# Pacing of the row scatters on the GpSimd queue in the spread stage

A Trainium2 kernel in raw Bass, reviewed for correctness before it was run.

## The reference

~~~python
import numpy as np
import jax
import jax.numpy as jnp
def _softmax(x, axis=-1):
    return jax.nn.softmax(x, axis=axis)
def _gelu(x):
    return jax.nn.gelu(x, approximate=True)
def _silu(x):
    return jax.nn.silu(x)
def _sigmoid(x):
    return jax.nn.sigmoid(x)
def _layernorm(x, axis=-1, eps=1e-05):
    m = jnp.mean(x, axis=axis, keepdims=True)
    v = jnp.var(x, axis=axis, keepdims=True)
    return (x - m) / jnp.sqrt(v + eps)
def _scatter_add(tgt, idx, src, axis=0):
    return tgt.at[idx].add(src)
def _segment_sum(src, seg, n):
    return jax.ops.segment_sum(src, seg, n)
kernel_name = 'mk_gnn_resnorm_d2_gnn_r8_538fb1'
def setup_inputs(seed: int=0):
    np.random.seed(seed)
    _w = jnp.asarray
    def _rec_inputs():
        import jax
        import jax.numpy as jnp
        _gk = jax.random.key(seed)
        x = -0.0005121 + 1.001 * jax.random.normal(jax.random.fold_in(_gk, 1), (6250, 64), jnp.float32)
        _s = jax.random.randint(jax.random.fold_in(_gk, 2), (100000,), 0, 6250, jnp.int32)
        _d = jax.random.randint(jax.random.fold_in(_gk, 3), (100000,), 0, 6250, jnp.int32)
        _loop = jnp.arange(6250, dtype=jnp.int32)
        src = jnp.concatenate([_s, _d, _loop])
        dst = jnp.concatenate([_d, _s, _loop])
        _o = jnp.argsort(dst, stable=True)
        src = src[_o]
        dst = dst[_o]
        edge_attr_64 = -5.3897e-05 + 0.999841 * jax.random.normal(jax.random.fold_in(_gk, 11), (206250, 64), jnp.float32)
        return (x, src, dst, edge_attr_64)
    x, src, dst, edge_attr_64 = _rec_inputs()
    def _L0_gnn_setup():
        import jax, jax.numpy as jnp
        import numpy as np
        N_NODES = 6250
        N_EDGES = 50000
        DIM = 64
        HEADS = 4
        BN_EPS = 1e-05
        def glorot(key, shape, fan_in, fan_out):
            std = np.sqrt(6.0 / (fan_in + fan_out))
            return jax.random.uniform(key, shape, jnp.float32, -std, std)
        def segment_softmax(a, seg, num_segments):
            m = jax.ops.segment_max(a, seg, num_segments=num_segments)
            e = jnp.exp(a - m[seg])
            s = jax.ops.segment_sum(e, seg, num_segments=num_segments)
            return e / (s[seg] + 1e-16)
        key = jax.random.key(seed)
        ks = jax.random.split(key, 6)
        x = jax.random.normal(ks[0], (N_NODES, DIM), jnp.float32)
        edge_attr = jax.random.normal(ks[1], (N_EDGES, DIM), jnp.float32)
        edge_index = jax.random.randint(ks[2], (2, N_EDGES), 0, N_NODES, jnp.int64)
        W = glorot(ks[3], (2 * DIM, HEADS * DIM), 2 * DIM, HEADS * DIM)
        att = glorot(ks[4], (1, HEADS, 2 * DIM), 2 * DIM, 1)
        bias = jnp.zeros((DIM,), jnp.float32)
        bn_gamma = jnp.ones((HEADS,), jnp.float32)
        bn_beta = jnp.zeros((HEADS,), jnp.float32)
        return {'x': x, 'edge_attr': edge_attr, 'W': W, 'att': att, 'bias': bias, 'bn_gamma': bn_gamma, 'bn_beta': bn_beta, 'edge_index': edge_index}
    _L0_gnn_all = _L0_gnn_setup()
    _L0_gnn_in = {k: v for k, v in _L0_gnn_all.items() if k in ('W', 'att', 'bias', 'bn_gamma', 'bn_beta')}
    del _L0_gnn_all
    def _L1_gnn_setup():
        import jax, jax.numpy as jnp
        import numpy as np
        N_NODES = 12500
        def gcn_conv(x, src, dst, W, b):
            n = x.shape[0]
            h = x @ W
            ones = jnp.ones(src.shape[0], dtype=x.dtype)
            deg = jax.ops.segment_sum(ones, dst, num_segments=n)
            dinv = jnp.where(deg > 0, jax.lax.rsqrt(deg), 0.0)
            norm = dinv[src] * dinv[dst]
            msgs = h[src] * norm[:, None]
            out = jax.ops.segment_sum(msgs, dst, num_segments=n)
            return out + b
        key = jax.random.key(seed)
        ks = jax.random.split(key, 4)
        d = 64
        n_edges = 156250
        x = jax.random.normal(ks[0], (N_NODES, d), dtype=jnp.float32)
        edge_index = jax.random.randint(ks[1], (2, n_edges), 0, N_NODES, dtype=jnp.int64)
        W1 = jax.random.normal(ks[2], (d, d), dtype=jnp.float32) / np.sqrt(d)
        b1 = jnp.zeros((d,), dtype=jnp.float32)
        W2 = jax.random.normal(ks[3], (d, d), dtype=jnp.float32) / np.sqrt(d)
        b2 = jnp.zeros((d,), dtype=jnp.float32)
        return {'x': x, 'edge_index': edge_index, 'W1': W1, 'b1': b1, 'W2': W2, 'b2': b2}
    _L1_gnn_all = _L1_gnn_setup()
    _L1_gnn_in = {k: v for k, v in _L1_gnn_all.items() if k in ('W1', 'b1', 'W2', 'b2')}
    del _L1_gnn_all
    return {'x': x, 'src': src, 'dst': dst, 'edge_attr_64': edge_attr_64, 'L0_gnn_W': _L0_gnn_in['W'], 'L0_gnn_att': _L0_gnn_in['att'], 'L0_gnn_bias': _L0_gnn_in['bias'], 'L0_gnn_bn_gamma': _L0_gnn_in['bn_gamma'], 'L0_gnn_bn_beta': _L0_gnn_in['bn_beta'], 'L1_gnn_W1': _L1_gnn_in['W1'], 'L1_gnn_b1': _L1_gnn_in['b1'], 'L1_gnn_W2': _L1_gnn_in['W2'], 'L1_gnn_b2': _L1_gnn_in['b2']}
def reference(x, src, dst, edge_attr_64, L0_gnn_W, L0_gnn_att, L0_gnn_bias, L0_gnn_bn_gamma, L0_gnn_bn_beta, L1_gnn_W1, L1_gnn_b1, L1_gnn_W2, L1_gnn_b2):
    import jax
    import jax.numpy as jnp
    def _L0_gnn_ref(x, edge_attr, W, att, bias, bn_gamma, bn_beta, edge_index):
        import jax, jax.numpy as jnp
        import numpy as np
        N_NODES = 6250
        N_EDGES = 50000
        DIM = 64
        HEADS = 4
        BN_EPS = 1e-05
        def glorot(key, shape, fan_in, fan_out):
            std = np.sqrt(6.0 / (fan_in + fan_out))
            return jax.random.uniform(key, shape, jnp.float32, -std, std)
        def segment_softmax(a, seg, num_segments):
            m = jax.ops.segment_max(a, seg, num_segments=num_segments)
            e = jnp.exp(a - m[seg])
            s = jax.ops.segment_sum(e, seg, num_segments=num_segments)
            return e / (s[seg] + 1e-16)
        act = jax.nn.softplus
        i, j = (edge_index[0], edge_index[1])
        x_i = x[i]
        x_j = x[j]
        out_i = act(jnp.concatenate([x_i, edge_attr], -1) @ W).reshape(-1, HEADS, DIM)
        out_j = act(jnp.concatenate([x_j, edge_attr], -1) @ W).reshape(-1, HEADS, DIM)
        alpha = act((jnp.concatenate([out_i, out_j], -1) * att).sum(-1))
        mu = alpha.mean(0)
        var = alpha.var(0)
        alpha = (alpha - mu) * jax.lax.rsqrt(var + BN_EPS) * bn_gamma + bn_beta
        alpha = act(alpha)
        alpha = segment_softmax(alpha, i, N_NODES)
        msg = out_j * alpha[:, :, None]
        aggr = jax.ops.segment_sum(msg, i, num_segments=N_NODES)
        out = aggr.mean(1) + bias
        return out
    def _L1_gnn_ref(x, edge_index, W1, b1, W2, b2):
        import jax, jax.numpy as jnp
        import numpy as np
        N_NODES = 12500
        def gcn_conv(x, src, dst, W, b):
            n = x.shape[0]
            h = x @ W
            ones = jnp.ones(src.shape[0], dtype=x.dtype)
            deg = jax.ops.segment_sum(ones, dst, num_segments=n)
            dinv = jnp.where(deg > 0, jax.lax.rsqrt(deg), 0.0)
            norm = dinv[src] * dinv[dst]
            msgs = h[src] * norm[:, None]
            out = jax.ops.segment_sum(msgs, dst, num_segments=n)
            return out + b
        n = x.shape[0]
        loop = jnp.arange(n, dtype=edge_index.dtype)
        src = jnp.concatenate([edge_index[0], loop])
        dst = jnp.concatenate([edge_index[1], loop])
        h = gcn_conv(x, src, dst, W1, b1)
        h = gcn_conv(h, src, dst, W2, b2)
        return jax.nn.relu(h)
    edge_index = jnp.stack([src, dst])
    x = _layernorm(x + _L0_gnn_ref(x, edge_attr_64, L0_gnn_W, L0_gnn_att, L0_gnn_bias, L0_gnn_bn_gamma, L0_gnn_bn_beta, edge_index), axis=-1)
    x = _layernorm(x + _L1_gnn_ref(x, edge_index, L1_gnn_W1, L1_gnn_b1, L1_gnn_W2, L1_gnn_b2), axis=-1)
    return x
_drawn_inputs = setup_inputs
def setup_inputs(seed=0):
    import zlib
    import numpy as np
    out = dict(_drawn_inputs(seed))
    spreads = {'L0_gnn_bias': (0.0, 0.1),
     'L0_gnn_bn_gamma': (1.0, 0.6),
     'L0_gnn_bn_beta': (0.0, 0.8),
     'L1_gnn_b1': (0.0, 0.1),
     'L1_gnn_b2': (0.0, 0.1)}
    factors = {}
    for name, (base, spread) in spreads.items():
        noise = np.random.default_rng([zlib.crc32(name.encode()), seed]).standard_normal(out[name].shape)
        drawn = base * np.exp(spread * noise) if base else spread * noise
        out[name] = jnp.asarray(drawn.astype(out[name].dtype))
    for name, factor in factors.items():
        out[name] = (out[name] * factor).astype(out[name].dtype)
    return out
~~~

## The kernel before

This version passed the check below.

Parts that the change does not touch are left out, as marked.

~~~python
import concourse.bass as bass
from concourse import mybir
from contextlib import ExitStack
fp32 = mybir.dt.float32
bf16 = mybir.dt.bfloat16
i32 = mybir.dt.int32
ALU = mybir.AluOpType
ACT = mybir.ActivationFunctionType
AX = mybir.AxisListType
P = 128
D = 64
H = 4
C = H * D
K = 8
UT = 2
BU = 6
PRE = 3
BC = 7
GD = 8
GB = P // GD
GT = 3
REL = 12
WIN = 42
PARTS = 3
RW = C + D + 2
NR_BUF = 4
GQ = GB // NR_BUF
CODE = 1024
EXACT = 256
RANGE = 60.0
fp16 = mybir.dt.float16
CAP_SP = 20.0
EXP_CAP = 4.0e8
BN_EPS = 1e-5
LN_EPS = 1e-5
# ... lines 36 to 102 left out
def gnn_kernel(nc, x, src, dst, ea, W, att, bias, gamma, beta, W1, b1, W2, b2, out):
    z = Sizes(x.shape[0], src.shape[0])
    NB, HB = z.NB, z.HB
# ... lines 106 to 111 left out
    def sb(ctx, name, shape, dt):
        return ctx.enter_context(nc.sbuf_tensor(own(name), shape, dt))
    def ps(ctx, name, shape, dt):
        return ctx.enter_context(nc.psum_tensor(own(name), shape, dt))
    def sem(ctx, name):
# ... lines 117 to 119 left out
        stages[ctx].append(nc.alloc_semaphore(own(name)))
# ... lines 121 to 124 left out
    with top:
        m = {"x_in": x}
        m["rows"] = [nc.dram_tensor(f"rows{h}", (P * n, RW), fp32).ap() for h, n in enumerate(z.TTR)]
        m["rows_d"] = nc.dram_tensor("rows_d", (P * z.TTD, 2), fp32).ap()
        m["ptab"] = nc.dram_tensor("ptab", (HB * P * PARTS, C), bf16).ap()
        m["dlow"] = nc.dram_tensor("dlow", (P, z.NG * K), bf16).ap()
        m["blk"] = nc.dram_tensor("blk", (3, P * z.UC), i32).ap()
        m["pairs"] = nc.dram_tensor("pairs", (z.NG * P * K + GT * P, 2), fp32).ap()
        m["adj"] = nc.dram_tensor("adj", (NB, P, NB * P), bf16).ap()
        m["gtab"] = [nc.dram_tensor(f"gtab{n}", (NB * P, D), fp32).ap() for n in range(2)]
# ... lines 135 to 199 left out
def key_stage(nc, z, m, sb, ps, sem, x, src, dst):
    NB, HB, NG, T = z.NB, z.HB, z.NG, z.NG * K
# ... lines 202 to 506 left out
def tally_stage(nc, z, m, sb, ps, sem):
    HB, NG = z.HB, z.NG
# ... lines 509 to 521 left out
        oh_ready = [sem(ctx, f"oht_ready{j}") for j in range(2)]
        oh_used = [sem(ctx, f"oht_used{j}") for j in range(2)]
        block = ctx.enter_context(nc.Block())
        @block.sync
        def _(eng):
            eng.wait_ge(blk_ready, 1)
            eng.dma_start(m["blk"][2:3, :].rearrange("n (p c) -> p (n c)", c=z.UC), blki[:, :]).then_inc(blk_out, 16)
            eng.wait_ge(blk_out, 16)
            eng.dma_start(m["blkS"][0:1, 1, 0:z.NUD], m["blk"][2:3, 0:z.NUD]).then_inc(blk_out, 16)
            eng.wait_ge(blk_out, 32)
        @block.gpsimd
        def _(eng):
            eng.iota(uidx[:, :], [[1, z.UC]], base=0, channel_multiplier=z.UC,
                     allow_small_or_imprecise_dtypes=True).then_inc(made, 1)
        @block.vector
        def _(eng):
            c = Count()
            def done(ins):
                ins.then_inc(v, c.up() and 1)
                eng.wait_ge(v, c.n)
            def one_hots(i):
                for j in range(2):
                    wait(eng, oh_used[j], i)
                    eng.tensor_tensor(oh[j][:, :].rearrange("p (k h) -> p k h", h=HB),
                                      m["io50"][:, None, :].to_broadcast([P, K, HB]),
                                      m["hi_dst"][:, span((2 * i + j) * K, K)][:, :, None].to_broadcast([P, K, HB]),
                                      ALU.is_equal).then_inc(oh_ready[j], 1)
            rounds(eng, NG // 2, one_hots)
            eng.wait_ge(counted, 1)
            done(eng.tensor_reduce(cnt[:, :], psc[:, 0:K * HB].rearrange("p (k h) -> p h k", h=HB), AX.X, ALU.add))
            done(eng.tensor_scalar(cnti[:, :], cnt[:, :], float(P * UT - 1), None, ALU.add))
            done(eng.tensor_scalar(cnti[:, :], cnti[:, :], 8, None, ALU.arith_shift_right))
            done(eng.tensor_copy(uni[:, :], cnti[:, :]))
            done(eng.tensor_tensor_scan(incl[:, :], m["onesf"][:, 0:HB], uni[:, :], 0.0, ALU.mult, ALU.add))
            done(eng.tensor_tensor(cnt[:, :], incl[:, :], uni[:, :], ALU.subtract))
            done(eng.tensor_scalar(m["base"][:, 2, :], cnt[:, :], float(P * UT), None, ALU.mult))
            eng.wait_ge(made, 1)
            done(eng.tensor_tensor(cmp[:, :, :], uidx[:, :, None].to_broadcast([P, z.UC, HB]),
                                   incl[:, None, :].to_broadcast([P, z.UC, HB]), ALU.is_ge))
            done(eng.tensor_reduce(blkf[:, :], cmp[:, :, :], AX.X, ALU.add))
            eng.tensor_scalar(blki[:, :], blkf[:, :], float(z.NB), None, ALU.min).then_inc(blk_ready, 1)
        @block.tensor
        def _(eng):
            def counts(i, first=False, last=False):
                for j in range(2):
                    eng.wait_ge(oh_ready[j], i + 1)
                    eng.matmul(psc[:, 0:K * HB], m["onesb"][:, :], oh[j][:, :], start=(first and j == 0),
                               stop=(last and j == 1), skip_group_check=True).then_inc(oh_used[j], 1)
            counts(0, first=True)
            with eng.Fori(1, NG // 2 - 1) as i:
                counts(i)
            counts(NG // 2 - 1, last=True)
            eng.wait_ge(oh_used[1], NG // 2)
            eng.sem_inc(counted, 1)
def spread_stage(nc, z, m, sb, ps, sem, ea):
    NB, HB, NG = z.NB, z.HB, z.NG
    PW = PARTS * WIN
    LO, DST = C + D, C + D + 1
    with ExitStack() as ctx:
        rows = [sb(ctx, f"rowS{s}", [P, K, RW], fp32) for s in range(NR_BUF)]
        idx = [sb(ctx, f"idx{s}", [P, K], i32) for s in range(NR_BUF)]
        oh = [sb(ctx, f"ohr{j}", [P, K + 1, HB], bf16) for j in range(2)]
        ranks = sb(ctx, "ranks", [P, K, HB], fp32)
        posf = sb(ctx, "posf", [P, K], fp32)
        posi = sb(ctx, "posi", [P, K], i32)
        lane = sb(ctx, "lane", [P, K], i32)
        tile = sb(ctx, "tile", [P, K], i32)
        eaS = [sb(ctx, f"eaS{j}", [P, K, D], fp32) for j in range(2)]
        eaT = [sb(ctx, f"eaT{j}", [P, K // 2, P], fp32) for j in range(2)]
        low = [sb(ctx, f"low{j}", [P, K * P], bf16) for j in range(2)]
        ohT = [sb(ctx, f"ohT{j}", [P, P, K], bf16) for j in range(2)]
        win = [sb(ctx, f"win{j}", [P, C], bf16) for j in range(2)]
        lg = [sb(ctx, f"lgS{h}", [P, 2, 2 * C], fp32) for h in range(2)]
        pair = [sb(ctx, f"pairS{q}", [P, GT, 2], fp32) for q in range(GQ)]
        code = [sb(ctx, f"code{r}", [P, GT], fp32) for r in range(2)]
        one_s = [sb(ctx, f"one_s{r}", [P, GT, P], bf16) for r in range(2)]
        one_c = [sb(ctx, f"one_c{r}", [P, GT, z.GC], bf16) for r in range(2)]
        cnts = [sb(ctx, f"cnts{u}", [P, NB, GB, GD], bf16) for u in range(2)]
        turned = ps(ctx, "turnedS", [P, K // 2, P], fp32)
        pre = [ps(ctx, f"preS{h}", [P, 2, 2 * C], fp32) for h in range(2)]
        psr = ps(ctx, "psr", [P, 512], fp32)
        psa = [ps(ctx, f"psa{r}", [P, 512], fp32) for r in range(2)]
        cleared, v, begun = sem(ctx, "ohpad"), sem(ctx, "v_spread"), sem(ctx, "scatter_begun")
        ea_in = [sem(ctx, f"ea_in{j}") for j in range(2)]
        ea_kept = sem(ctx, "ea_kept")
        sent = [sem(ctx, f"sent{s}") for s in range(NR_BUF)]
        low_in = [sem(ctx, f"low_in{j}") for j in range(2)]
        win_in = [sem(ctx, f"win_in{j}") for j in range(2)]
        pair_in, cols_made, built, copied = ([sem(ctx, f"{n}{q}") for q in range(GQ)] for n in (
            "pair_in", "cols_made", "built", "copied"))
        oh_ready, ohT_made, ranked, summed, idx_ready, turned_ready, evacuated = (sem(ctx, n) for n in (
            "oh_ready", "ohT_made", "ranked", "summed", "idx_ready", "turned_ready", "evacuated"))
        pre_ready, exp_done, out_ready = ([sem(ctx, f"{n}S{h}") for h in range(2)] for n in (
            "pre_ready", "exp_done", "out_ready"))
        code_ready = sem(ctx, "code_ready")
        deg_ready = sem(ctx, "deg_ready")
        stored = [sem(ctx, f"adj_stored{u}") for u in range(2)]
        block = ctx.enter_context(nc.Block())
        full, tail = z.rem // K, z.rem % K
        ea_g = ea[0:(NG - 1) * P * K, :].rearrange("(g p k) d -> g p k d", p=P, k=K)
        last = ea[(NG - 1) * P * K:z.E, :]
        low_g = m["dlow"].rearrange("p t -> (p t)").rearrange("(g o e) -> g o e", o=1, e=P * K)
        def step(b, s):
            return NR_BUF * b + s
        def later(b, s, d):
            return b + (s + d) // NR_BUF, (s + d) % NR_BUF
        def ea_landed(b, s):
            t = step(b, s)
            short = isinstance(t, int) and t == NG - 1 and full
            return (turns(b, s) + 1) * 16 + (16 if short else 0)
        def exists(b, s):
            return not isinstance(b, int) or step(b, s) < NG
        def dense(b):
            return not isinstance(b, int) or b < NB
        def turns(b, s):
            return NR_BUF // 2 * b + s // 2
        def closes(b, s):
            return s == 1 and (not isinstance(b, int) or 0 < b <= NB)
        def by_half(eng, emit):
            cut = z.groups[0] // NR_BUF
            rounds(eng, cut, lambda b: emit(b, 0))
            rounds(eng, NB, lambda b: emit(b, 1), cut)
        def after(eng, emit):
            for t in range(NR_BUF * NB, NG):
                emit(t // NR_BUF, t % NR_BUF)
        @block.sync
        def _(eng):
            def load_ea(b, s):
                t = step(b, s)
                j = s % 2
                wait(eng, turned_ready, t - 1)
                wait(eng, ea_kept, t - 1)
                to = eaS[j][:, :, :]
                if isinstance(t, int) and t == NG - 1:
                    if full:
                        eng.dma_start(to[0:full, :, :], last[0:full * K, :].rearrange("(p k) d -> p k d", k=K))\
                           .then_inc(ea_in[j], 16)
                    eng.dma_start(to[full:full + 1, 0:tail, :],
                                  last[full * K:, :].rearrange("(p k) d -> p k d", p=1)).then_inc(ea_in[j], 16)
                else:
                    a = ea_g[t] if isinstance(t, int) else ea_g[bass.ds(t, 1)].rearrange("o p k d -> (o p) k d")
                    eng.dma_start(to, a).then_inc(ea_in[j], 16)
            def load_low(b, s):
                j = s % 2
                t = step(b, s)
                wait(eng, ohT_made, t - 1)
                a = low_g[t] if isinstance(t, int) else low_g[bass.ds(t, 1)].rearrange("a o e -> (a o) e")
                eng.dma_start(low[j][0:PW, :], a.to_broadcast([PW, P * K])).then_inc(low_in[j], 16)
            def load_window(b, s):
                j = s % 2
                t = step(b, s)
                d = eng.value_load(m["dst"][0:1, span(t * K, 1)], min_val=0, max_val=z.N - 1)
                wait(eng, pre_ready[1], t - 1)
                eng.dma_start(win[j][0:PW, :], m["ptab"][bass.ds(d * PARTS, PW), :]).then_inc(win_in[j], 16)
            def load_pairs(b, s, q):
                t = step(b, s)
                e = eng.value_load(m["startS"][0:1, span(t * GQ + q, 1)], min_val=0, max_val=NG * P * K)
                wait(eng, cols_made[q], t)
                eng.dma_start(pair[q][:, :, :].rearrange("p k c -> p (k c)"),
                              m["pairs"][bass.ds(e, GT * P), :].rearrange("(p k) c -> p (k c)", k=GT))\
                   .then_inc(pair_in[q], 16)
            def body(b, s):
                near, two = later(b, s, 1), later(b, s, 2)
                if exists(*two):
                    load_ea(*two)
                    load_low(*two)
                more = dense(near[0])
                if more:
                    load_pairs(*near, 0)
                    load_pairs(*near, 1)
                if exists(*two):
                    load_window(*two)
                if more:
                    load_pairs(*near, 2)
                    load_pairs(*near, 3)
            def blocks(b):
                for s in range(NR_BUF):
                    body(b, s)
            for s in range(2):
                load_ea(0, s)
                load_low(0, s)
                load_window(0, s)
            for q in range(GQ):
                load_pairs(0, 0, q)
            rounds(eng, NB, blocks)
            after(eng, body)
        @block.gpsimd
        def _(eng):
            def scatter(b, s, h=1):
                t = step(b, s)
                eng.wait_ge(ea_kept, t + 1)
                eng.wait_ge(idx_ready, t + 1)
                for part in range(2):
                    eng.wait_ge(out_ready[part], t + 1)
                    eng.sem_inc(begun, 1)
                    for k in range(part * K // 2, (part + 1) * K // 2):
                        eng.indirect_dma_start(
                            out=m["rows"][h], out_offset=bass.IndirectOffsetOnAxis(ap=idx[s][:, k:k + 1], axis=0),
                            in_=rows[s][:, k, :], in_offset=None).then_inc(sent[s], 16)
                    if part == 0:
                        eng.wait_ge(sent[s], b * 16 * K + 16 * K // 2)
            def blocks(b, h):
                for s in range(NR_BUF):
                    scatter(b, s, h)
            by_half(eng, blocks)
            after(eng, scatter)
            for s in range(NR_BUF):
                eng.wait_ge(sent[s], (NG + NR_BUF - 1 - s) // NR_BUF * 16 * K)
        @block.vector
        def _(eng):
            steps = 6
            def hots(b, s):
                j = s % 2
                t = step(b, s)
                wait(eng, ranked, t - 1)
                eng.tensor_tensor(
                    oh[j][:, 0:K, :], m["io50"][:, None, :].to_broadcast([P, K, HB]),
                    m["hi_src"][:, span(t * K, K)][:, :, None].to_broadcast([P, K, HB]),
                    ALU.is_equal).then_inc(oh_ready, 1)
            def windows(b, s):
                j = s % 2
                t = step(b, s)
                eng.wait_ge(low_in[j], (turns(b, s) + 1) * 16)
                wait(eng, pre_ready[1], t - 1)
                eng.tensor_scalar(ohT[j][0:PW, :, :].rearrange("p l k -> p (l k)"), low[j][0:PW, :],
                                  m["wsc"][0:PW, span(t, 1)], None, ALU.is_equal).then_inc(ohT_made, 1)
            def rank(b, s, h, between):
                t = step(b, s)
                j = s % 2
                count = Count()
                def own(ins, k):
                    ins.then_inc(v, count.up() and 1)
                    between(k)
                    eng.wait_ge(v, t * steps + count.n)
                wait(eng, sent[s], b * 16 * K)
                eng.tensor_copy(rows[s][:, :, LO], m["nlo"][:, span(t * K, K)])
                eng.tensor_copy(rows[s][:, :, DST].bitcast(i32), m["dst"][:, span(t * K, K)])
                eng.wait_ge(ranked, t + 1)
                own(eng.tensor_tensor(
                    ranks[:, :, :], psr[:, 0:K * HB].rearrange("p (k h) -> p k h", h=HB),
                    m["base"][:, h, None, :].to_broadcast([P, K, HB]), ALU.add), 0)
                if closes(b, s):
                    eng.wait_ge(deg_ready, b)
                    eng.tensor_copy(m["deg"][:, span(b - 1, 1)], psr[:, (K + 1) * HB:(K + 1) * HB + 1])
                eng.tensor_tensor(m["base"][:, h, :], m["base"][:, h, :],
                                  psr[:, K * HB:(K + 1) * HB], ALU.add).then_inc(summed, 1)
                own(eng.tensor_tensor(ranks[:, :, :], ranks[:, :, :], oh[j][:, 0:K, :], ALU.mult), 1)
                own(eng.tensor_reduce(posf[:, :], ranks[:, :, :], AX.X, ALU.add), 2)
                own(eng.tensor_copy(posi[:, :], posf[:, :]), 3)
                eng.tensor_scalar(lane[:, :], posi[:, :], P - 1, None, ALU.bitwise_and).then_inc(v, count.up() and 1)
                own(eng.tensor_scalar(tile[:, :], posi[:, :], 7, None, ALU.arith_shift_right), 4)
                assert count.n == steps
                eng.scalar_tensor_tensor(idx[s][:, :], lane[:, :], float(z.TTR[h]), tile[:, :], ALU.mult, ALU.add)\
                   .then_inc(idx_ready, 1)
            def codes(b, s, q):
                t = step(b, s)
                r = q % 2
                eng.wait_ge(pair_in[q], (t + 1) * 16)
                o, c = before(t, q, 2, GQ)
                wait(eng, built[o], c)
                eng.tensor_scalar(code[r][:, :], pair[q][:, :, 1], m["codes"][:, span(t * GQ + q, 1)], None,
                                  ALU.subtract).then_inc(code_ready, 1)
            def column(b, s, q, k):
                t = step(b, s)
                r = q % 2
                if k == 0:
                    eng.wait_ge(code_ready, t * GQ + q + 1)
                eng.tensor_scalar(one_c[r][:, k, :], m["ioc"][:, :], code[r][:, k:k + 1], None, ALU.is_equal)
                ins = eng.tensor_scalar(one_s[r][:, k, :], m["io128b"][:, :], pair[q][:, k, 0:1], 0.0, ALU.add,
                                        ALU.is_equal)
                if k == GT - 1:
                    ins.then_inc(cols_made[q], 1)
            def adj(b, s, q):
                codes(b, s, q)
                for k in range(GT):
                    column(b, s, q, k)
            def body(b, s, h=1):
                nxt = later(b, s, 1)
                def between(k):
                    if dense(b):
                        if k == 0:
                            codes(b, s, 1)
                        elif k < 4:
                            column(b, s, 1, k - 1)
                        else:
                            codes(b, s, 2)
                rank(b, s, h, between)
                if dense(b):
                    for k in range(GT):
                        column(b, s, 2, k)
                if exists(*nxt):
                    hots(*nxt)
                    windows(*nxt)
                if dense(b):
                    adj(b, s, 3)
                if dense(nxt[0]):
                    adj(*nxt, 0)
            def blocks(b, h):
                for s in range(NR_BUF):
                    body(b, s, h)
            for j in range(2):
                eng.memset(oh[j][:, K, :], 0.0).then_inc(cleared, 1)
            hots(0, 0)
            windows(0, 0)
            adj(0, 0, 0)
            by_half(eng, blocks)
            after(eng, body)
        @block.scalar
        def _(eng):
            def keep(b, s, q, u):
                t = step(b, s)
                r = q % 2
                if s == 0 and q == 0:
                    if isinstance(b, int):
                        wait(eng, stored[u], b // 2 * 16)
                    else:
                        eng.wait_ge(stored[u], (b - u) * 8)
                    wait(eng, deg_ready, b - 1)
                eng.wait_ge(built[q], t + 1)
                eng.activation(cnts[u][:, :, GQ * s + q, :], psa[r][:, 0:z.GC].rearrange("p (t d) -> p t d", d=GD),
                               ACT.Copy).then_inc(copied[q], 1)
            def softplus(b, s, h):
                t = step(b, s)
                eng.wait_ge(pre_ready[h], t + 1)
                wait(eng, out_ready[h], t)
                eng.activation(lg[h][:, :, :], pre[h][:, :, :], ACT.Exp,
                               accum_out=m["exps"][:, span(2 * t + h, 1)]).then_inc(exp_done[h], 1)
                eng.wait_ge(exp_done[h], t + 1)
                eng.activation(rows[s][:, 4 * h:4 * h + 4, 0:C].rearrange("p (a q) c -> p q a c", q=2),
                               lg[h][:, :, :].rearrange("p q (a c) -> p q a c", c=C), ACT.Ln,
                               bias=1.0).then_inc(out_ready[h], 1)
            def evacuate(b, s):
                t = step(b, s)
                eng.wait_ge(turned_ready, t + 1)
                wait(eng, pre_ready[1], t - 1)
                eng.activation(eaT[s % 2][:, :, :], turned[:, :, :], ACT.Copy).then_inc(evacuated, 1)
                wait(eng, sent[s], b * 16 * K)
                eng.wait_ge(ea_in[s % 2], ea_landed(b, s))
                eng.activation(rows[s][:, :, C:C + D], eaS[s % 2][:, :, :], ACT.Copy).then_inc(ea_kept, 1)
            def body(b, s, u=None):
                nxt = later(b, s, 1)
                if u is not None:
                    keep(b, s, 0, u)
                softplus(b, s, 0)
                if u is not None:
                    keep(b, s, 1, u)
                softplus(b, s, 1)
                if exists(*nxt):
                    evacuate(*nxt)
                if u is not None:
                    keep(b, s, 2, u)
                    keep(b, s, 3, u)
                    if s == NR_BUF - 1:
                        for q in range(GQ):
                            eng.wait_ge(copied[q], step(b, s) + 1)
                        to = m["adj"][b] if isinstance(b, int) else m["adj"][bass.ds(b, 1)].rearrange("o p c -> (o p) c")
                        eng.dma_start(to, cnts[u][:, :, :, :].rearrange("p s g d -> p (s g d)")).then_inc(stored[u], 16)
            def one(b, u):
                for s in range(NR_BUF):
                    body(b, s, u)
            def two(i):
                for u in range(2):
                    one(2 * i + u, u)
            eng.preload_act_table_set("natural_log_exp_and_others")
            evacuate(0, 0)
            rounds(eng, NB // 2, two)
            if NB % 2:
                one(NB - 1, 0)
            after(eng, body)
            for u in range(2):
                eng.wait_ge(stored[u], (NB + 1 - u) // 2 * 16)
        @block.tensor
        def _(eng):
            def turn(b, s):
                t = step(b, s)
                eng.wait_ge(ea_in[s % 2], ea_landed(b, s))
                wait(eng, evacuated, t)
                for g in range(K // 2):
                    mm = eng.transpose(turned[:, g, :], eaS[s % 2][:, 2 * g:2 * g + 2, :].rearrange("p k d -> p (k d)"), m["ident"][:, :])
                mm.then_inc(turned_ready, 1)
            def count(b, s, u):
                j = s % 2
                t = step(b, s)
                eng.wait_ge(oh_ready, t + 1)
                wait(eng, summed, t)
                if closes(b, s):
                    for q in range(GQ):
                        eng.wait_ge(copied[q], t - 1)
                    for c in range(NB):
                        mm = eng.matmul(psr[:, (K + 1) * HB:(K + 1) * HB + 1],
                                        cnts[1 - u][:, c, :, :].rearrange("p g d -> p (g d)"), m["onesb"][:, 0:1],
                                        start=(c == 0), stop=(c == NB - 1), skip_group_check=True)
                    mm.then_inc(deg_ready, 1)
                eng.matmul(psr[:, 0:(K + 1) * HB], m["tri"][:, :], oh[j][:, :, :].rearrange("p k h -> p (k h)"),
                           start=True, stop=False, skip_group_check=True)
                for d in range(1, K + 1):
                    mm = eng.matmul(psr[:, d * HB:(K + 1) * HB], m["onesb"][:, :],
                                    oh[j][:, 0:K + 1 - d, :].rearrange("p k h -> p (k h)"),
                                    start=False, stop=(d == K), skip_group_check=True)
                mm.then_inc(ranked, 1)
            def product(b, s, h):
# ... lines 923 to 976 left out
def sort_stage(nc, z, m, sb, ps, sem):
    HB, NG, T = z.HB, z.NG, z.NG * K
    n_sort = NG // 2
    with ExitStack() as ctx:
# ... lines 981 to 994 left out
        filled, fill_ready = sem(ctx, "filled_d"), sem(ctx, "filld_ready")
        sent = [sem(ctx, f"sentD{j}") for j in range(2)]
        oh_ready = [sem(ctx, f"ohd_ready{j}") for j in range(2)]
        oh_used = [sem(ctx, f"ohd_used{j}") for j in range(2)]
# ... lines 999 to 1009 left out
        def _(eng):
# ... lines 1011 to 1013 left out
            def scatter(i):
                for j in range(2):
                    eng.wait_ge(idx_ready[j], i + 1)
                    eng.sem_inc(begun, 1)
                    for k in range(K):
                        eng.indirect_dma_start(
                            out=m["rows_d"], out_offset=bass.IndirectOffsetOnAxis(ap=idx[j][:, k:k + 1], axis=0),
                            in_=rows[j][:, k, :], in_offset=None).then_inc(sent[j], 16)
            rounds(eng, n_sort, scatter)
            for j in range(2):
                eng.wait_ge(sent[j], n_sort * 16 * K)
        @block.vector
        def _(eng):
# ... lines 1027 to 1038 left out
            def rank(i, j):
                g = (2 * i + j) * K
                step = Count()
                def own(ins):
                    ins.then_inc(v, step.up() and 1)
                    eng.wait_ge(v, (i * 2 + j) * steps + step.n)
                wait(eng, sent[j], i * 16 * K)
                eng.tensor_copy(rows[j][:, :, 0].bitcast(i32), m["src"][:, span(g, K)])
                eng.tensor_copy(rows[j][:, :, 1], m["lo"][:, span(g, K)])
# ... lines 1048 to 1164 left out
def table_stage(nc, z, m, sb, ps, sem, W):
    HB = z.HB
# ... lines 1167 to 1237 left out
def half_stage(nc, z, m, sb, ps, sem, att):
    HB, NU = z.HB, z.NU
# ... lines 1240 to 1400 left out
def edge_stage(nc, z, m, sb, ps, sem, att, W):
    HB, NU = z.HB, z.NU
# ... lines 1403 to 1611 left out
def softmax_stage(nc, z, m, sb, ps, sem, gamma, beta):
    TT = z.TT
    A = m["alpha"]
# ... lines 1615 to 1716 left out
def node_max_stage(nc, z, m, sb, ps, sem):
    A = m["alpha"]
# ... lines 1719 to 1800 left out
def weight_stage(nc, z, m, sb, ps, sem):
    A = m["alpha"]
# ... lines 1803 to 1819 left out
def message_stage(nc, z, m, sb, ps, sem):
    n_it = z.NU // BU
    with ExitStack() as ctx:
        oj = [sb(ctx, f"oj{j}", [P, UT, H, D], fp32) for j in range(BU)]
        ND = BU
# ... lines 1825 to 1936 left out
def node_stage(nc, z, m, sb, ps, sem, bias):
    NB = z.NB
# ... lines 1939 to 2015 left out
def dense_stage(nc, z, m, sb, ps, sem, n):
    NB, NS = z.NB, BC
# ... lines 2018 to 2065 left out
def gather_stage(nc, z, m, sb, ps, sem, n):
    n_it = z.NUD // BU
    with ExitStack() as ctx:
# ... lines 2069 to 2074 left out
        NS = 2 * BU
# ... lines 2076 to 2158 left out
def close_stage(nc, z, m, sb, ps, sem, n, b, out):
    NB = z.NB
# ... lines 2161 to 2197 left out
_INS = ['x', 'src', 'dst', 'edge_attr_64', 'L0_gnn_W', 'L0_gnn_att', 'L0_gnn_bias', 'L0_gnn_bn_gamma',
        'L0_gnn_bn_beta', 'L1_gnn_W1', 'L1_gnn_b1', 'L1_gnn_W2', 'L1_gnn_b2']
def kernel(**inputs):
# ... lines 2201 to 2206 left out
    for name in _INS:
        a = _np.ascontiguousarray(inputs[name])
        arrays[f"in_{name}_dram"] = a
        args.append(nc.dram_tensor(f"in_{name}_dram", a.shape, _mybir.dt.from_np(a.dtype), kind="ExternalInput").ap())
    shape = inputs['x'].shape
    args.append(nc.dram_tensor("out_0_dram", shape, _mybir.dt.float32, kind="ExternalOutput").ap())
# ... lines 2213 to 2216 left out
~~~

## The change

The spread stage writes each group of eight row columns to their sorted places in DRAM with indirect DMAs, issued in two halves of four as the softplus halves become ready. Between the halves the GpSimd queue pauses so that only a bounded number of scatters is in flight. The change shortens that pause: the second half may start once three scatters' worth of completions has arrived, so that the last transfer overlaps the issue of the next ones. Buffer reuse stays guarded by the full counts that the Vector and Scalar engines wait for.

~~~diff
--- before.py
+++ after.py
@@ -718,9 +718,9 @@
                         eng.indirect_dma_start(
                             out=m["rows"][h], out_offset=bass.IndirectOffsetOnAxis(ap=idx[s][:, k:k + 1], axis=0),
                             in_=rows[s][:, k, :], in_offset=None).then_inc(sent[s], 16)
                     if part == 0:
-                        eng.wait_ge(sent[s], b * 16 * K + 16 * K // 2)
+                        eng.wait_ge(sent[s], b * 16 * K + 16 * (K // 2 - 1))
             def blocks(b, h):
                 for s in range(NR_BUF):
                     scatter(b, s, h)
             by_half(eng, blocks)
~~~

## The check

The check is the build for the chip, then a run in the instruction-level simulator with its race detector on. The run must end, and the outputs must be finite and agree with the reference within bounds. The ways it can end:

A. it passes
B. a data race: two accesses to the same memory (SBUF, PSUM or DRAM) that nothing orders, a PSUM bank conflict among them
C. a semaphore race: a wait that different increments can meet, or an increment or clear that is not ordered with a wait and can change what the wait sees
D. deadlock or hang: instructions wait on each other for ever, whether the build finds the cycle, the simulator stops, or the run times out
E. NaN or inf turns up in an output or on the way
F. wrong values: finite, but they differ from the reference by more than the check allows
G. a read of memory that was never written or still holds another tile's data, or an access out of bounds
H. the build refuses the kernel: no space, an operand or instruction that the hardware rules do not allow, or a check of the builder such as low-precision accumulation
I. the chip stops the program with an error

## The review, before the run

**What changed.** Only the GpSimd wait between the halves of `scatter` differs. With `K = 8` the threshold falls from `b*128 + 64` to `b*128 + 48`. Buffers, shapes, dtypes, operands and increments are the same.

**Count of `sent[s]`.** Each step issues eight indirect DMAs, each with `.then_inc(sent[s], 16)`, so 128 per turn of buffer `s`. Before part 0 of turn `b`, GpSimd has passed `eng.wait_ge(idx_ready, t + 1)`. Vector increments `idx_ready` only after `wait(eng, sent[s], b * 16 * K)`. So the semaphore stands at exactly `b*128` with nothing outstanding on it.

Part 0 then puts four DMAs in flight, and the value climbs towards `b*128 + 64`. The old wait asked for all 64, which only all four completions can give. The new wait asks for 48 of the 64.

**Which increments meet 48?** No wait stands between the four `indirect_dma_start` calls of part 0, so nothing in the code orders their completions. Any three of four whole completions can reach 48: {0,1,2}, {0,1,3}, {0,2,3} or {1,2,3}. On the chip partial engine increments also mix. The Trainium skill's page "DMA: Bandwidth & Descriptors" says that two DMAs through one engine are not ordered, and that an intermediate value on a shared semaphore does not identify which transfer landed. The wait therefore establishes no definite predecessor. This is the place that deserves the least trust.

**Do the other waits keep to full counts?**
- `low_in[j]`, `win_in[j]` and `pair_in[q]` each have at most one load in flight. Its successor is held by `ohT_made`, `pre_ready[1]` or `cols_made[q]`.
- `ea_in[j]` receives two DMAs at the short last group, and `ea_landed` adds the extra 16, so the wait covers both.
- `stored[u]` is split by parity even though all stores come from the Scalar queue.
- `rank` and `evacuate` wait for `b * 16 * K`, and the stage end waits for every increment.

In the DMA code shown for this stage, every other wait is for the complete outstanding count. The changed line is the exception.

**Data hazards.** `rows[s]` and `idx[s]` are read by the scatters. They are rewritten by Vector and Scalar only after `sent[s] >= b*128`, which counts all eight DMAs of the previous turn. The relaxed wait does not guard either buffer. Part 1 reads `rows[s][:, 4:8, :]`, protected by `out_ready[1]`, and other columns of `idx[s]`. Safe.

**DRAM writes.** Four scatters of a half were already unordered in the passing version. Indices come from the exclusive ranks plus base, and their computation is untouched. Now a leftover part-0 scatter can overlap part 1. That adds no conflict if rows are distinct, which the earlier concurrency already relied on.

**Hang.** The threshold is lower and still reachable, so no wait becomes unsatisfiable. In-flight depth grows by about one DMA. `sort_stage` already issues eight per buffer over two buffers with no middle wait, so descriptor pressure is not a likely failure.

**Values and build.** If execution continues, the same bytes go to the same rows, and the final waits cover everything. No operand rule is touched, and the register-held `b` appears in the same form of expression.

**What decides it.** Functionally the middle wait is only a throttle, so the numbers should be right. The check also runs a race detector. If it treats DMAs of one GpSimd queue as completing in order, 48 means the first three and the kernel passes. If it treats them as unordered, the wait is ambiguous from the first step at `b = 0`, `s = 0`. The split of DMA semaphores by slot, and a throttle that originally drained a half completely, both fit the stricter rule.

Chances: A 27%, B 4%, C 64%, D 2%, E 0.5%, F 1%, G 0.5%, H 0.5%, I 0.5%.

Forecast: C

## The result

The version failed with a semaphore race.

~~~text
SemaphoreRace: Pool (I-3878) waits for semaphore $106 sent0 >= 48, which can be met by Pool (I-3866) (incremented it to 16), Pool (I-3869) (incremented it to 32), Pool (I-3872) (incremented it to 48) and also by Pool (I-3869) (incremented it to 32), Pool (I-3872) (incremented it to 48), Pool (I-3875) (incremented it to 64): on hardware the wait may pass after either.
~~~

## The repair

A later version passed the same check. Against the failing version:

~~~diff
--- before.py
+++ after.py
@@ -571,18 +571,19 @@
             with eng.Fori(1, NG // 2 - 1) as i:
                 counts(i)
             counts(NG // 2 - 1, last=True)
             eng.wait_ge(oh_used[1], NG // 2)
             eng.sem_inc(counted, 1)
 def spread_stage(nc, z, m, sb, ps, sem, ea):
     NB, HB, NG = z.NB, z.HB, z.NG
     PW = PARTS * WIN
     LO, DST = C + D, C + D + 1
+    FIRST = K // 2 - 1
     with ExitStack() as ctx:
         rows = [sb(ctx, f"rowS{s}", [P, K, RW], fp32) for s in range(NR_BUF)]
         idx = [sb(ctx, f"idx{s}", [P, K], i32) for s in range(NR_BUF)]
         oh = [sb(ctx, f"ohr{j}", [P, K + 1, HB], bf16) for j in range(2)]
         ranks = sb(ctx, "ranks", [P, K, HB], fp32)
         posf = sb(ctx, "posf", [P, K], fp32)
         posi = sb(ctx, "posi", [P, K], i32)
         lane = sb(ctx, "lane", [P, K], i32)
         tile = sb(ctx, "tile", [P, K], i32)
@@ -598,18 +599,19 @@
         one_c = [sb(ctx, f"one_c{r}", [P, GT, z.GC], bf16) for r in range(2)]
         cnts = [sb(ctx, f"cnts{u}", [P, NB, GB, GD], bf16) for u in range(2)]
         turned = ps(ctx, "turnedS", [P, K // 2, P], fp32)
         pre = [ps(ctx, f"preS{h}", [P, 2, 2 * C], fp32) for h in range(2)]
         psr = ps(ctx, "psr", [P, 512], fp32)
         psa = [ps(ctx, f"psa{r}", [P, 512], fp32) for r in range(2)]
         cleared, v, begun = sem(ctx, "ohpad"), sem(ctx, "v_spread"), sem(ctx, "scatter_begun")
         ea_in = [sem(ctx, f"ea_in{j}") for j in range(2)]
         ea_kept = sem(ctx, "ea_kept")
+        early = [sem(ctx, f"early{s}") for s in range(NR_BUF)]
         sent = [sem(ctx, f"sent{s}") for s in range(NR_BUF)]
         low_in = [sem(ctx, f"low_in{j}") for j in range(2)]
         win_in = [sem(ctx, f"win_in{j}") for j in range(2)]
         pair_in, cols_made, built, copied = ([sem(ctx, f"{n}{q}") for q in range(GQ)] for n in (
             "pair_in", "cols_made", "built", "copied"))
         oh_ready, ohT_made, ranked, summed, idx_ready, turned_ready, evacuated = (sem(ctx, n) for n in (
             "oh_ready", "ohT_made", "ranked", "summed", "idx_ready", "turned_ready", "evacuated"))
         pre_ready, exp_done, out_ready = ([sem(ctx, f"{n}S{h}") for h in range(2)] for n in (
             "pre_ready", "exp_done", "out_ready"))
@@ -711,28 +713,28 @@
                 t = step(b, s)
                 eng.wait_ge(ea_kept, t + 1)
                 eng.wait_ge(idx_ready, t + 1)
                 for part in range(2):
                     eng.wait_ge(out_ready[part], t + 1)
                     eng.sem_inc(begun, 1)
                     for k in range(part * K // 2, (part + 1) * K // 2):
                         eng.indirect_dma_start(
                             out=m["rows"][h], out_offset=bass.IndirectOffsetOnAxis(ap=idx[s][:, k:k + 1], axis=0),
-                            in_=rows[s][:, k, :], in_offset=None).then_inc(sent[s], 16)
+                            in_=rows[s][:, k, :], in_offset=None).then_inc(early[s] if k < FIRST else sent[s], 16)
                     if part == 0:
-                        eng.wait_ge(sent[s], b * 16 * K + 16 * (K // 2 - 1))
+                        eng.wait_ge(early[s], (b + 1) * 16 * FIRST)
             def blocks(b, h):
                 for s in range(NR_BUF):
                     scatter(b, s, h)
             by_half(eng, blocks)
             after(eng, scatter)
             for s in range(NR_BUF):
-                eng.wait_ge(sent[s], (NG + NR_BUF - 1 - s) // NR_BUF * 16 * K)
+                eng.wait_ge(sent[s], (NG + NR_BUF - 1 - s) // NR_BUF * 16 * (K - FIRST))
         @block.vector
         def _(eng):
             steps = 6
             def hots(b, s):
                 j = s % 2
                 t = step(b, s)
                 wait(eng, ranked, t - 1)
                 eng.tensor_tensor(
                     oh[j][:, 0:K, :], m["io50"][:, None, :].to_broadcast([P, K, HB]),
@@ -747,19 +749,19 @@
                                   m["wsc"][0:PW, span(t, 1)], None, ALU.is_equal).then_inc(ohT_made, 1)
             def rank(b, s, h, between):
                 t = step(b, s)
                 j = s % 2
                 count = Count()
                 def own(ins, k):
                     ins.then_inc(v, count.up() and 1)
                     between(k)
                     eng.wait_ge(v, t * steps + count.n)
-                wait(eng, sent[s], b * 16 * K)
+                wait(eng, sent[s], b * 16 * (K - FIRST))
                 eng.tensor_copy(rows[s][:, :, LO], m["nlo"][:, span(t * K, K)])
                 eng.tensor_copy(rows[s][:, :, DST].bitcast(i32), m["dst"][:, span(t * K, K)])
                 eng.wait_ge(ranked, t + 1)
                 own(eng.tensor_tensor(
                     ranks[:, :, :], psr[:, 0:K * HB].rearrange("p (k h) -> p k h", h=HB),
                     m["base"][:, h, None, :].to_broadcast([P, K, HB]), ALU.add), 0)
                 if closes(b, s):
                     eng.wait_ge(deg_ready, b)
                     eng.tensor_copy(m["deg"][:, span(b - 1, 1)], psr[:, (K + 1) * HB:(K + 1) * HB + 1])
@@ -849,19 +851,19 @@
                 eng.wait_ge(exp_done[h], t + 1)
                 eng.activation(rows[s][:, 4 * h:4 * h + 4, 0:C].rearrange("p (a q) c -> p q a c", q=2),
                                lg[h][:, :, :].rearrange("p q (a c) -> p q a c", c=C), ACT.Ln,
                                bias=1.0).then_inc(out_ready[h], 1)
             def evacuate(b, s):
                 t = step(b, s)
                 eng.wait_ge(turned_ready, t + 1)
                 wait(eng, pre_ready[1], t - 1)
                 eng.activation(eaT[s % 2][:, :, :], turned[:, :, :], ACT.Copy).then_inc(evacuated, 1)
-                wait(eng, sent[s], b * 16 * K)
+                wait(eng, sent[s], b * 16 * (K - FIRST))
                 eng.wait_ge(ea_in[s % 2], ea_landed(b, s))
                 eng.activation(rows[s][:, :, C:C + D], eaS[s % 2][:, :, :], ACT.Copy).then_inc(ea_kept, 1)
             def body(b, s, u=None):
                 nxt = later(b, s, 1)
                 if u is not None:
                     keep(b, s, 0, u)
                 softplus(b, s, 0)
                 if u is not None:
                     keep(b, s, 1, u)
~~~

## Which parts matter

Each of these was run through the same check:

- only the part of the repair at lines 580 to 580 (from `with ExitStack() as ctx:`) of the failing version: failed with a semaphore race, as before
- only the part of the repair at lines 607 to 607 (from `sent = [sem(ctx, f"sent{s}") for s in range(NR_BUF)]`) of the failing version: failed with a semaphore race, as before
- the repair without its part at lines 720 to 722 (from `in_=rows[s][:, k, :], in_offset=None).then_inc(sent[s], 16)`) of the failing version: failed with a semaphore race, as before
- the repair without its part at lines 729 to 729 (from `eng.wait_ge(sent[s], (NG + NR_BUF - 1 - s) // NR_BUF * 16 * K)`) of the failing version: deadlocked ("DeadlockException: Deadlock detected! / simulate(): machine quiescent with 5 timeline(s) still parked — deadlock: /   core 0 I-10404: parked on SemWait { wait: SyncWait { sync_type: semaphore, id: 97, ant_name: Some("barrier_Pool_Activation_PE_DVE_SP_release"), wait_mode: sem_ge_imm, wait_value: Some(1), wait_reg: None }, receive_overhead_ns: 4 }")
- the repair without its part at lines 756 to 756 (from `wait(eng, sent[s], b * 16 * K)`) of the failing version: deadlocked ("DeadlockException: Deadlock detected! / simulate(): machine quiescent with 6 timeline(s) still parked — deadlock: /   core 0 I-39588: parked on SemWait { wait: SyncWait { sync_type: semaphore, id: 123, ant_name: Some("cols_made1"), wait_mode: sem_ge_reg, wait_value: None, wait_reg: Some("SP_tmp_3005") }, receive_overhead_ns: 0 }")
- the repair without its part at lines 858 to 858 (from `wait(eng, sent[s], b * 16 * K)`) of the failing version: deadlocked ("DeadlockException: Deadlock detected! / simulate(): machine quiescent with 11 timeline(s) still parked — deadlock: /   core 0 I-39581: parked on SemWait { wait: SyncWait { sync_type: semaphore, id: 105, ant_name: Some("ea_kept"), wait_mode: sem_ge_reg, wait_value: None, wait_reg: Some("SP_tmp_3005") }, receive_overhead_ns: 0 }")

## Why

**The fault.** In `scatter`, part 0 issues four indirect DMAs (`K // 2` of them). Each carries `.then_inc(sent[s], 16)`, and no wait stands between them. The GpSimd queue then meets `eng.wait_ge(sent[s], b * 16 * K + 16 * (K // 2 - 1))`.

With `K = 8` the wait asks for `b*128 + 48`, while the four DMAs outstanding bring the semaphore to `b*128 + 64`. So it asks for three completions out of four, and nothing says which three.

**The message by arithmetic.** The value 48 means `b = 0`, and `sent0` means `s = 0`, so this is the first step of the stage. Its first four increments of `sent0` are I-3866, I-3869, I-3872 and I-3875, which take it to 16, 32, 48 and 64. In issue order they are k = 0 to 3.

The first three reach 48. If the first of them finishes last, the other three also sum to 48. The tool prints these two sets and objects that the wait may pass after either. The version before the change asked for 64, which only all four can give, and it passed.

**What the repair does.** It puts k = 0, 1, 2 on a semaphore of their own: `.then_inc(early[s] if k < FIRST else sent[s], 16)` with `FIRST = 3`. GpSimd then waits `eng.wait_ge(early[s], (b + 1) * 16 * FIRST)`. Each turn adds exactly 48 to `early[s]` and the wait asks for all of it, so only one set of increments can meet it. The fourth DMA may still be in flight when part 1 starts, so the shortened pause is kept.

This is a cure and not a silenced check. Reuse of `rows[s]` and `idx[s]` stays covered, although `rank` and `evacuate` now wait on `sent[s]` alone. The full count of `sent[s]` for a turn includes k = 4 to 7. GpSimd issues those only after its wait on `early[s]`, so the first three have finished by then.

**What the part runs decide.**
- Defining `FIRST` alone, or allocating `early` alone, fails as before. Both only supply names.
- The repair without lines 720 to 722 fails as before. That part removes the race.
- The three remaining edits follow from moving three increments away: `sent[s]` now gains 80 per turn instead of 128. Without any one of them the kernel deadlocks.

The deadlocks:
- **Line 756 left old.** Vector in `rank(1, 0)` waits for `sent[0] >= 128`, but turn 0 gives 80. The next increments of `sent[0]` come from GpSimd's `scatter(1, 0)`, which before issuing waits on `idx_ready`, incremented at the end of that same `rank`. The printed waiter on `cols_made1` fits this: Vector increments it in `column`, beyond its own wait.
- **Line 858 left old.** Scalar in `evacuate(1, 0)` waits for 128. `scatter(1, 0)` waits first on `ea_kept`, which that `evacuate` increments after its wait. The printed waiter on `ea_kept` fits.
- **Line 729 left old.** GpSimd's closing wait asks for 128 per turn when 80 were given, with no scatter left to issue. The printed waiter is on a barrier release whose name lists all five engines, which fits Pool never arriving but does not single it out.

**Not settled.** Each deadlock message prints one parked instruction, so the cycles above are read from the code. The tool names two sets, while by count {k0, k1, k3} and {k0, k2, k3} would also reach 48. No run shows whether the shorter pause is faster, or what the failing version would have computed.

## On a chip

The ambiguity is real on a chip: the Trainium skill's page "DMA: Bandwidth & Descriptors" says the engines of one DMA finish independently and that a wait on a semaphore shared by DMAs in flight can pass before an earlier one has fully landed. By the code, wrong data is not expected here, provided the scattered rows are distinct, because the middle wait guards no SBUF buffer and `rank` and `evacuate` still wait for all eight completions; what would vary is when part 1 starts and how many scatters are in flight. No run on a chip is shown.

## The review in hindsight

The review was right and chose the right letter. The deciding step was the count: "The new wait asks for 48 of the 64", followed by "no wait stands between the four `indirect_dma_start` calls of part 0". It placed the trouble at `b = 0`, `s = 0`, where the tool reported it, and correctly found the buffers safe through the `b * 16 * K` waits.

It left 27% on a pass in case the checker kept DMAs of one queue in order. The page it cites speaks against such an order on the chip.

One small flaw is "In-flight depth grows by about one DMA." That holds when a completion counts as a whole. The review had said earlier that partial engine increments mix on the chip. There the 16 missing increments can be spread over all four part-0 transfers, so all eight scatters of a step may be unfinished at once.

## What to carry to other kernels

When a threshold on a DMA semaphore changes, count the increments that can be outstanding at the wait: if the wait asks for fewer than all of them, different completions can meet it and the checker can report a semaphore race, even where the wait only paces the queue. To wait for some of a batch, give those DMAs their own semaphore and wait for its full count. After moving increments to another semaphore, recompute every wait on the old one, the closing wait included; here each wait left at the old count deadlocked. Check also that each reuse of a buffer is still ordered after the DMAs whose increments were moved.
